# A change to a kernel

A Trainium2 kernel in raw Bass. Each change is traced through the code before it is run; then its result is given, and at the end why.

## The inputs

From the reference program:

~~~python
kernel_name = 'mk_xattn_seq_d1_seqx_r4_95ed9b'
~~~

The reference program's inputs, by name, type and shape:

~~~text
x: float32 [4, 512, 512]
ctx_2048: float32 [4, 512, 512]
mask_BxS2_bf1: bool [4, 512]
L0_xattn_ln1_w: float32 [512]
L0_xattn_ln1_b: float32 [512]
L0_xattn_q_w: float32 [512, 512]
L0_xattn_q_b: float32 [512]
L0_xattn_k_w: float32 [512, 512]
L0_xattn_k_b: float32 [512]
L0_xattn_v_w: float32 [512, 512]
L0_xattn_v_b: float32 [512]
L0_xattn_cproj_w: float32 [512, 512]
L0_xattn_cproj_b: float32 [512]
L0_xattn_ln2_w: float32 [512]
L0_xattn_ln2_b: float32 [512]
L0_xattn_fc_w: float32 [512, 2048]
L0_xattn_fc_b: float32 [2048]
L0_xattn_proj_w: float32 [2048, 512]
L0_xattn_proj_b: float32 [512]
~~~

## The kernel

This version passes the check below. Parts that the changes do not touch are left out, as marked.

~~~python
import concourse.bass as bass
from concourse import mybir
from contextlib import ExitStack
def cross_attention_block(nc: bass.Bass, x, ctxT, mask, vecs, q_w, k_w, v_w, c_w, c_b, fc_w, pj_w, pj_b, out):
    F32 = mybir.dt.float32
    R = mybir.dt.float32r
    U8 = mybir.dt.uint8
    ALU = mybir.AluOpType
    ACT = mybir.ActivationFunctionType
    AX = mybir.AxisListType
    B = 4
    SCALE = 1.0 / float(32 ** 0.5)
    EPS = 1e-5
    NS = 16
    NF = 16
    NI = 4 * NS
    NJ = B * NF
    ctx = ExitStack()
    with ctx:
        def sb(name, shape, dt):
            return ctx.enter_context(nc.sbuf_tensor(name, shape, dt))
        BIG = sb("BIG", [128, 24576], R)
        with nc.sbuf_tensor("WK", [128, 8192], R) as WK:
            pass
        with nc.sbuf_tensor("Pt", [128, 6, 2, 512], F32) as Pt, nc.sbuf_tensor("HN", [128, 4, 512], F32) as HN:
            pass
        SLX = sb("SLX", [128, 8192], R)
# ... lines 28 to 35 stand in the diff
        R0 = sb("R0", [128, 4, 512], F32)
        R1 = sb("R1", [128, 4, 512], F32)
        R2 = sb("R2", [128, 4, 512], F32)
        FU = sb("FU", [128, 2, 512], F32)
# ... lines 40 to 43 left out
        vec = cols[:, 0:28].rearrange("p (v k) -> p v k", k=4)
# ... lines 45 to 50 left out
        mx = sb("mx", [128, 2, 16], F32)
        rc = sb("rc", [128, 16], F32)
        mT = sb("mT", [16, 128], R)
        def part(base, off, k):
            return base[:, off:off + 2048].rearrange("p (k n) -> p k n", k=k)
        WV = [part(BIG, i * 2048, 4) for i in range(2)]
        WKQ = [part(WK, i * 2048, 4) for i in range(4)]
        CT = [[part(BIG, 4096 + (2 * i + s) * 2048, 4) for s in range(2)] for i in range(2)]
        XT = [[part(BIG, 12288 + (2 * i + s) * 2048, 4) for s in range(2)] for i in range(2)]
        QK = [BIG[:, 20480 + i * 1024:20480 + (i + 1) * 1024].rearrange("p (s n) -> p s n", s=2) for i in range(4)]
        WC = [part(BIG, 20480 + i * 2048, 4) for i in range(2)]
        STK = [[part(BIG, 4096 * i + s * 2048, 4) for s in range(2)] for i in (1, 3, 2)]
        AT = [part(BIG, 16384 + s * 2048, 4) for s in range(2)]
        YT = [YT0, YT1]
        LN = [HN, R0, R0, R0]
# ... lines 66 to 71 left out
        def bank(i):
            return ps[i // 2][:, i % 2, :]
        qs = nc.dram_tensor("qs", (NS, 2, 4, 32, 512), F32, kind="Internal").ap()
        ks = nc.dram_tensor("ks", (NS, 2, 4, 32, 512), F32, kind="Internal").ap()
        hd = nc.dram_tensor("hd", (16, 128, 512), F32, kind="Internal").ap()
# ... lines 77 to 79 left out
        cv = ctxT.rearrange("b (k p) n -> b p k n", p=128)
# ... lines 81 to 84 left out
        RAW_X = [(3, 0), (2, 1), (0, 2), (2, 2)]
# ... lines 86 to 99 stand in the diff
            for h in range(parts):
                S[f"d_raw{i}{h}"] = ctx.enter_context(nc.semaphore(f"s_d_raw{i}{h}"))
        class Lane:
# ... lines 103 to 105 left out
            def wait_ge(self, name, n):
# ... lines 107 to 152 stand in the diff
            if hp and m >= 27:
                return "v_ac", m - 26
            return "g_ac", 2 * m + hp + 1 if m < 27 else m + 28
# ... lines 156 to 164 left out
        def _(eng):
# ... lines 166 to 170 left out
            def store_qk(b, g, which):
                kq = 8 * b + g + (4 if which else 0)
                n = kq % 4
                scr = (ks, qs)[which]
                for h, done in ((0, "a_qh"), (1, "v_ql")):
                    sp.wait_ge(done, kq + 1)
                    eng.dma_start(scr[4 * b + g, h].rearrange("j d t -> (j d) t"),
                                  QK[n][:, h, :].bitcast(F32)).then_inc(S[f"d_qk{n}"], 16)
            def load_stack(s):
                n = s % 3
# ... lines 181 to 187 stand in the diff
                else:
                    sp.wait_ge("p_ra", last_s2(s - 3))
                sp.wait_ge(f"d_qk{s % 4}", 32 * (2 * (s // 4) + 2))
                sp.wait_ge("d_mk", 16)
# ... lines 192 to 196 left out
                    "o (a t) -> o a t", a=1).broadcast_to([1, 4, 512])).then_inc(sem, 16)
# ... lines 198 to 203 stand in the diff
                    sp.wait_ge("p_pv", 48)
                else:
                    sp.wait_ge(*lows(f - 2))
                eng.dma_start(RW[:, n, 0:512].rearrange("p (k n) -> p k n", k=4),
                              kp(fc_w)[:, :, f * 128:(f + 1) * 128]).then_inc(S[f"d_w{n}"], 16)
# ... lines 209 to 215 stand in the diff
                    sp.wait_ge("p_ym", 4 * (b - 1))
                for c in range(4):
                    sp.wait_ge(f"d_hd{c}", 16 * (b + 1))
                    eng.dma_start(LN[b][:, c, :], hd[4 * b + c]).then_inc(S[f"d_h{c}"], 16)
# ... lines 220 to 234 left out
            sp.wait_ge("v_lo", 9)
            sp.wait_ge("g_lo", 1)
            load_raw(2, xv[1], 2)
# ... lines 238 to 243 stand in the diff
                    load_stack(0)
                if b == 0:
                    sp.wait_ge("p_tr", 4)
                    load_raw(3, cv[2], 2)
# ... lines 248 to 263 left out
            for i in range(NI):
                s, kc = divmod(i, 4)
                b = i // 16
                if kc == 0 and s >= 1 and s + 2 < NS:
                    load_stack(s + 2)
                for m in range(4):
# ... lines 270 to 287 stand in the diff
                    load_slab(1)
                if i in SLABS:
                    load_slab(SLABS.index(i) + 2)
            sp.wait_ge("g_xc", 16)
            eng.dma_start(cbt[:, :], pj_b.partition_broadcast(128)).then_inc(S["d_pb"], 16)
            load_slab(6)
            for i in range(NJ + 1):
                b, f = divmod(i, NF)
                if i >= 1 and f == 0:
                    for c in range(4):
                        sp.wait_ge("v_o", 4 * (b - 1) + c + 1)
# ... lines 299 to 305 stand in the diff
                if i == 9:
# ... lines 307 to 320 left out
        def _(eng):
            pe = Lane(eng)
            def mm3(outp, a, b, first, last):
# ... lines 324 to 350 stand in the diff
                    if which:
                        pe.wait_ge("v_hi", 5)
                        if h:
                            pe.wait_ge("a_hi", 7)
# ... lines 355 to 357 left out
                    else:
                        pe.wait_ge("a_hi", 5 + h)
                        if h:
# ... lines 361 to 373 stand in the diff
                pe.wait_ge("cst", 2)
                pe.wait_ge("v_nm", 4 * (b + 1))
                for k in range(4):
                    if b:
                        pe.wait_ge("v_fu", 4 * (b - 1) + k + 1)
                    for c in range(4):
# ... lines 380 to 416 stand in the diff
                s, kc = divmod(i, 4)
                b, g = divmod(s, 4)
                pe.wait_ge("a_ra", RA[("s2", i, 3)] + 1)
                pe.wait_ge("a_v", 4 * (b + 1))
                if kc == 0:
# ... lines 422 to 432 stand in the diff
                i = 4 * s + kc
                pe.wait_ge("cst", 3)
                pe.wait_ge(*added(i, 0))
                pe.wait_ge(*added(i, 1))
                if kc == 1:
# ... lines 438 to 444 stand in the diff
            def cproj(b, c, outp):
                pe.wait_ge("v_wc", 4)
                pe.wait_ge("a_ah", 4 * b + 4)
                pe.wait_ge("g_al", 4 * b + 4)
                for k in range(4):
                    ins = mm3(outp, [a[:, k, c * 128:(c + 1) * 128] for a in AT], [w[:, k, :] for w in WC], k == 0, k == 3)
                return ins
            def y_turn(b, k, bk):
                for c in range(4):
                    ins = eng.transpose(bk[:, c * 128:(c + 1) * 128], LN[b][:, c, k * 128:(k + 1) * 128], ident[:, :])
                return ins
            def fc(i):
# ... lines 457 to 466 left out
                for k in range(4):
                    ins = mm3(bank(4 + i % 2), [sl[h][:, k * 128:(k + 1) * 128] for h in range(2)],
                              [Y[:, h, k, :] for h in range(2)], k == 0, k == 3)
                ins.then_inc(S["p_fc"], 1)
            def pj(i):
# ... lines 472 to 474 left out
                for c in range(4):
                    if f == 0:
                        if b:
                            pe.wait_ge("v_o", 4 * (b - 1) + c + 1)
                        else:
                            pe.wait_ge("a_ra", NA)
# ... lines 481 to 504 stand in the diff
                    if b == 3 and g == 2:
                        turn_maxima(0)
                    proj_T(b, g, 1)
# ... lines 508 to 542 stand in the diff
                if i < NJ:
# ... lines 544 to 548 left out
                if 2 <= i < 6:
                    if i < 4:
# ... lines 551 to 563 stand in the diff
        @block.scalar
        def _(eng):
            act = Lane(eng)
# ... lines 567 to 573 stand in the diff
                                   ACT.Copy).then_inc(S["a_hi"], 1)
            def x_high(b):
                for k in range(4):
                    act.wait_ge("v_fu", 4 * b + k + 1)
# ... lines 578 to 607 stand in the diff
                act.wait_ge("v_at", s + 1)
# ... lines 609 to 618 stand in the diff
                if s:
                    act.wait_ge("v_at", s)
# ... lines 621 to 626 stand in the diff
                g = HN[:, n, :] if i < 12 else R1[:, n, :]
                act.wait_ge("p_fc", i + 1)
# ... lines 629 to 639 left out
            for h in range(2):
                act.wait_ge(f"d_raw2{h}", 16)
                eng.activation(WKQ[0][:, 2 * h:2 * h + 2, :], raw[2][:, 2 * h:2 * h + 2, :], ACT.Copy).then_inc(S["a_hi"], 1)
# ... lines 643 to 651 stand in the diff
                    qk_high(b, g, 0)
# ... lines 653 to 656 left out
                for g in range(4):
                    if b == 3 and g == 2:
                        copy_maxima(0)
# ... lines 660 to 669 stand in the diff
                    turn = MAXIMA[4 * i + m][1]
                    if turn is not None:
# ... lines 672 to 683 stand in the diff
                    act.wait_ge("d_wc", 16)
                    for n in range(4):
                        act.wait_ge(f"d_qk{n}", 256)
# ... lines 687 to 702 left out
        def _(eng):
            dve = Lane(eng)
            def statistics(src, slot, n, c):
                eng.bn_stats(st[:, c, :], src[:, c, :]).then_inc(S["v_bn"], 1)
# ... lines 707 to 712 left out
            def norm(src, slot, n, c):
                dve.wait_ge("g_rs", n + 1)
                eng.tensor_scalar(src[:, c, :], src[:, c, :], mv[:, slot, c, 0:1], rs[:, slot, c:c + 1],
                                  ALU.subtract, ALU.mult).then_inc(S["v_nm"], 1)
            def x_norm(b):
# ... lines 718 to 722 left out
                for c in range(4):
                    norm(raw[i], b % 2, b, c)
            def x_affine(b):
                dve.wait_ge("d_vec", 16)
# ... lines 727 to 733 stand in the diff
                        dve.wait_ge("g_xl", 4 * (b - 1) + k + 1)
                    eng.tensor_scalar(R2[:, k, :], bank(k), vec[:, 0, k:k + 1], vec[:, 1, k:k + 1],
# ... lines 736 to 756 stand in the diff
            def divide_b(s):
# ... lines 758 to 762 left out
            def divide_c(s):
# ... lines 764 to 767 left out
                eng.tensor_tensor(R1[:, 3, :], R1[:, 0, :], R1[:, 2, :], ALU.mult).then_inc(S["v_at"], 1)
            def split_slab(f):
                sl = slab(f)
# ... lines 771 to 777 stand in the diff
                    dve.wait_ge("p_ra", NA)
                else:
                    dve.wait_ge("p_pv", NI)
# ... lines 781 to 794 left out
                eng.tensor_copy(WV[0][:, h:h + 1, :], raw[0][:, h:h + 1, :]).then_inc(S["v_hi"], 1)
# ... lines 796 to 809 left out
            eng.tensor_scalar(mf, R2[0:4, 0, 0:128].bitcast(U8), 1.0, None, ALU.subtract).then_inc(S["v_mf"], 1)
            dve.wait_ge("v_mf", 1)
            eng.tensor_scalar(mf, mf, 2.0 ** 127, None, ALU.mult).then_inc(S["v_mf"], 1)
# ... lines 813 to 821 stand in the diff
                    if b == 0 and g == 2:
                        x_affine(0)
# ... lines 824 to 831 stand in the diff
                    qk_low(b, g, 1)
# ... lines 833 to 857 stand in the diff
                    r = (2 * i + 1) % 6
# ... lines 859 to 883 stand in the diff
            split_slab(5)
            for i in range(NJ + 1):
                b, f = divmod(i, NF)
# ... lines 887 to 910 left out
                    eng.tensor_tensor(R2[:, c, :], bank(6 + i % 2), R2[:, c, :], ALU.add).then_inc(S["v_cp"], 1)
# ... lines 912 to 930 left out
        def _(eng):
            pool = Lane(eng)
            def low(dst, src, high, name):
                eng.tensor_tensor(dst, src, high.bitcast(F32), ALU.subtract).then_inc(S[name], 1)
# ... lines 935 to 937 left out
                eng.tensor_tensor(rs[:, slot, :], ve[:, slot, :], mh[:, :], ALU.pow).then_inc(S["g_rs"], 1)
# ... lines 939 to 942 left out
            def ctx_low(b):
                i = RAW_C[b][0]
                for h in range(2):
# ... lines 946 to 951 stand in the diff
            def y_low(b, k):
                pool.wait_ge("a_xh", 16 + 4 * b + k + 1)
                low(YT[b % 2][:, 1, k, :], FU[:, k % 2, :], YT[b % 2][:, 0, k, :], "g_xl")
# ... lines 955 to 976 left out
            for b in (2, 3):
# ... lines 978 to 986 stand in the diff
                        pool.wait_ge("a_ra", RA[("s2", i, 2 * hp + 1)] + 1)
                        if i == 1:
                            pool.wait_ge("p_tr", 16)
                        else:
                            pool.wait_ge("p_sm", i // 2)
                        eng.tensor_tensor(R0[:, 2 * hp:2 * hp + 2, :], Pt[:, (r - 2) % 6, :, :], Pt[:, r, :, :],
# ... lines 993 to 1008 stand in the diff
            slab_low(5)
            for i in range(NJ):
                b, f = divmod(i, NF)
# ... lines 1012 to 1021 left out
                        eng.tensor_tensor(R2[:, c, :], R2[:, c, :], cbt[:, :], ALU.add).then_inc(S["g_hb"], 1)
# ... lines 1023 to 1030 left out
def kernel(**inputs):
# ... lines 1032 to 1043 left out
    for n, a in data.items():
        a = _np.ascontiguousarray(a)
        arrays[f"in_{n}"] = a
        args.append(nc.dram_tensor(f"in_{n}", a.shape, _mybir.dt.from_np(a.dtype), kind="ExternalInput").ap())
    args.append(nc.dram_tensor("out_0", (4, 512, 512), _mybir.dt.float32, kind="ExternalOutput").ap())
# ... lines 1049 to 1051 left out
~~~

## The check

Each version is built for the chip and then run in the instruction-level simulator with its race detector on. The run must end, and the outputs must be finite and agree with the reference within bounds. A version can fail by a data race, a semaphore race, a deadlock, NaN or inf, wrong values, a read of memory that it has not written, or a refusal by the build. The simulator fills memory that was never written with NaN and refuses most reads of bytes that still belong to an earlier tile.

## Change 1, to the kernel above

~~~diff
--- before.py
+++ after.py
@@ -28,8 +28,11 @@
         with nc.sbuf_tensor("RAWY", [128, 2, 4, 512], F32) as RAWY:
             pass
         YT0 = sb("YT0", [128, 2, 4, 512], R)
-        with nc.sbuf_tensor("V", [128, 16, 512], F32) as V:
-            pass
+        with nc.sbuf_tensor("V", [128, 2, 4, 512], F32) as V:
+            with nc.sbuf_tensor("CF", [128, 2, 4, 512], F32) as CF:
+                pass
+            with nc.sbuf_tensor("CV", [128, 2, 4, 512], R) as CV:
+                pass
         RW = sb("RW", [128, 2, 1024], F32)
         YT1 = sb("YT1", [128, 2, 4, 512], R)
         HR = sb("HR", [128, 2, 2, 512], R)
@@ -86,14 +89,14 @@
         RAW_C = [(1, 0), (1, 1), (3, 1), (1, 2)]
         S = {}
         for name in ("cst",
-                     "p_pj", "p_tr", "p_ra", "p_rb", "p_pv", "p_sm", "p_cp", "p_ym", "p_fc", "p_pr",
-                     "a_hi", "a_v", "a_qh", "a_xh", "a_ra", "a_pv", "a_ab", "a_ah", "a_wc", "a_g",
+                     "p_pj", "p_un", "p_tr", "p_ra", "p_rb", "p_pv", "p_sm", "p_cp", "p_ym", "p_fc", "p_pr",
+                     "a_hi", "a_cv", "a_v", "a_qh", "a_xh", "a_ra", "a_pv", "a_ab", "a_ah", "a_wc", "a_g",
                      "v_hi", "v_lo", "v_bn", "v_ag", "v_ve", "v_nm", "v_mf", "v_fu", "v_ql", "v_rb", "v_t1", "v_rc",
                      "v_t2", "v_at", "v_wc", "v_ac", "v_sh", "v_sl", "v_hh", "v_hl", "v_o", "v_cp",
-                     "g_rs", "g_lo", "g_xl", "g_ac", "g_al", "g_xc", "g_sl", "g_hb",
+                     "g_rs", "g_lo", "g_cv", "g_xl", "g_ac", "g_al", "g_xc", "g_sl", "g_hb",
                      "d_vec", "d_m8", "d_mk", "d_on", "d_cb", "d_pb", "d_wc", "d_m"):
             S[name] = ctx.enter_context(nc.semaphore("s_" + name))
-        for name, n in (("d_st", 3), ("d_qk", 4), ("d_xr", 4), ("d_hd", 4), ("d_h", 4), ("d_hb", 4), ("d_o", 4), ("d_w", 2)):
+        for name, n in (("d_st", 3), ("d_qk", 4), ("d_xr", 4), ("d_hd", 4), ("d_h", 4), ("d_hb", 4), ("d_o", 4), ("d_cv", 4), ("d_w", 2)):
             for i in range(n):
                 S[f"{name}{i}"] = ctx.enter_context(nc.semaphore(f"s_{name}{i}"))
         for i, parts in enumerate((4, 4, 2, 2)):
@@ -107,46 +110,73 @@
                 if self.met.get(name, 0) < n:
                     self.eng.wait_ge(S[name], n)
                     self.met[name] = n
-        def evicted(u):
-            b, n = divmod(u, 12)
+        def product_no(b, n):
+            return n if b == 0 else 8 * b + n
+        def made(b, n):
+            return "p_pj", product_no(b, n) + 1
+        def evicted(b, n):
             return ("a_v", 4 * b + n + 1) if n < 4 else ("v_ql", 8 * b + n - 3)
-        def proj_bank(u):
-            return 4 + (u + 1) % 4 if u < 44 else 6 + (u + 1) % 2
+        BESIDE = {}
+        for b in range(3):
+            for c in range(4):
+                BESIDE[16 * b + (2, 10, 11, 12)[c]] = ("v", b + 1, c)
+                BESIDE[16 * (b + 1) + (4, 6, 8, 9)[c]] = ("c", b, c)
+        UNITS = [BESIDE[i] for i in range(NI) if i in BESIDE]
+        YT_STEPS = (43, 45, 47, 49)
+        def ready(u):
+            return "p_un", UNITS.index(u) + 1
+        def left(u):
+            kind, b, c = u
+            return ("a_v" if kind == "v" else "v_cp", 4 * b + c + 1)
         def plan_maxima():
             rows, done, due = [], 24, []
-            for s in range(NS):
-                for kc in range(4):
-                    for _ in range(4):
-                        tile = None
-                        if done < 16 * NS and (done < 16 * (s + 2) or kc >= 2):
-                            tile = done
-                            done += 1
-                        due = [(q, n - 1) for q, n in due]
-                        turn = None
-                        if due and due[0][1] == 0:
-                            turn = due.pop(0)[0]
-                        if tile is not None and tile % 16 == 15:
-                            due.append((tile // 16, 4))
-                        rows.append((tile, turn))
+            for _ in range(4 * NI):
+                tile = done if done < 16 * NS else None
+                done += 1
+                due = [(q, n - 1) for q, n in due]
+                turn = due.pop(0)[0] if due and due[0][1] == 0 else None
+                if tile is not None and tile % 16 == 15:
+                    due.append((tile // 16, 4))
+                rows.append((tile, turn))
             return rows
         MAXIMA = plan_maxima()
-        def plan_rings():
-            a, b = {("mt", 0): 0}, {("s1", n): n for n in range(24)}
+        def plan_psum():
+            place, last, a, b = {}, {}, {}, {}
+            def put(key, bk, release):
+                place[key] = (bk, last.get(bk))
+                last[bk] = release
+            def ring_a(key, late):
+                put(key, (3, 4, 5)[len(a) % 3] if late else 3 + len(a) % 2, ("a_ra", len(a) + 1))
+                a[key] = len(a)
+            def ring_b(key):
+                put(key, len(b) % 3, ("v_rb", len(b) + 1))
+                b[key] = len(b)
+            for bt in range(B):
+                for n in range(0 if bt == 0 else 4, 12):
+                    u = product_no(bt, n)
+                    put((bt, n), 4 + (u + 1) % 4 if u < 32 else 6 + (u + 1) % 2, evicted(bt, n))
+            for k in range(4):
+                last[k] = ("v_fu", 12 + k + 1)
+            for n in range(24):
+                ring_b(("s1", n))
+            ring_a(("mt", 0), False)
+            place["pv"], place["sm"] = last[6], last[7]
             for i in range(NI):
+                late = i >= 58
+                if i in BESIDE:
+                    put(BESIDE[i], 5, left(BESIDE[i]))
                 for j in range(4):
-                    a[("s2", i, j)] = len(a)
-                    for m in ((), (0, 1), (2,), (3,))[j]:
-                        tile, turn = MAXIMA[4 * i + m]
-                        if tile is not None:
-                            b[("s1", tile)] = len(b)
-                        if turn is not None:
-                            a[("mt", turn)] = len(a)
-                    if j == 2 and i >= 20 and 5 <= i % 16 < 9:
-                        b[("cp", i // 16 - 1, i % 16 - 5)] = len(b)
-                if i in (40, 44, 48, 52):
-                    b[("yt", (i - 40) // 4)] = len(b)
-            return a, b
-        RA, RB = plan_rings()
+                    ring_a(("s2", i, j), late)
+                for m in range(4):
+                    tile, turn = MAXIMA[4 * i + m]
+                    if m == 3 and i in YT_STEPS:
+                        ring_b(("yt", YT_STEPS.index(i)))
+                    if tile is not None:
+                        ring_b(("s1", tile))
+                    if turn is not None:
+                        ring_a(("mt", turn), late)
+            return place, a, b
+        PSUM, RA, RB = plan_psum()
         NA, NB = len(RA), len(RB)
         def added(i, hp):
             m = i // 2
@@ -181,7 +211,7 @@
                 sem = S[f"d_st{n}"]
                 qd, kd = STK[n][0].bitcast(F32), STK[n][1].bitcast(F32)
                 if s < 3:
-                    sp.wait_ge("p_pj", (32, 36, 44)[s])
+                    sp.wait_ge(*made(*((2, 7), (2, 11), (3, 7))[s]))
                     sp.wait_ge("d_on", 16)
                     for row in (qd[96:97], kd[97:98]):
                         eng.dma_start(row, on.rearrange("(o a) t -> o a t", a=1).broadcast_to([1, 4, 512])).then_inc(sem, 16)
@@ -198,6 +228,11 @@
             def store_max(q):
                 sp.wait_ge("a_ra", RA[("mt", q)] + 1)
                 eng.dma_start(STK[q % 3][0].bitcast(F32)[97:98, :, :], mT[:, :].bitcast(F32)).then_inc(S["d_m"], 16)
+            def load_context(b):
+                if b > 1:
+                    sp.wait_ge(*ready(("v", b - 1, 3)))
+                for k in range(4):
+                    eng.dma_start(CF[:, 1, k, :], cv[b][:, k, :]).then_inc(S[f"d_cv{k}"], 16)
             def load_slab(f):
                 n = f % 2
                 if f < 2:
@@ -209,7 +244,7 @@
                 eng.dma_start(RW[:, n, 512:1024], pj_w[f * 128:(f + 1) * 128, :]).then_inc(S[f"d_w{n}"], 16)
             def ln2_load(b):
                 if b == 0:
-                    sp.wait_ge("p_pj", 48)
+                    sp.wait_ge(*made(3, 11))
                 elif b == 1:
                     sp.wait_ge("p_sm", 2 * NS)
                 else:
@@ -238,6 +273,7 @@
             for b in range(B):
                 if b == 3:
                     load_stack(1)
+                    load_context(1)
                 for g in range(4):
                     store_qk(b, g, 0)
                 if b == 2:
@@ -270,18 +306,20 @@
                     turn = MAXIMA[4 * i + m][1]
                     if turn is not None:
                         store_max(turn)
-                    if m == 2 and i >= 20 and 5 <= i % 16 < 9:
-                        c = i % 16 - 5
-                        sp.wait_ge("v_rb", RB[("cp", b - 1, c)] + 1)
-                        eng.dma_start(hd[4 * (b - 1) + c], R2[:, c, :]).then_inc(S[f"d_hd{c}"], 16)
-                if i % 16 == 8:
+                if i - 1 in BESIDE and BESIDE[i - 1][0] == "c":
+                    u = BESIDE[i - 1]
+                    sp.wait_ge(*left(u))
+                    eng.dma_start(hd[4 * u[1] + u[2]], R2[:, u[2], :]).then_inc(S[f"d_hd{u[2]}"], 16)
+                if i in (13, 29):
+                    load_context(b + 2)
+                if i % 16 == 11:
                     for c in range(4):
                         if b == 0:
                             sp.wait_ge("v_wc", c + 1)
                         else:
                             sp.wait_ge(f"d_hd{c}", 16 * b)
                         eng.dma_start(R2[:, c, :], xv[b][:, c, :]).then_inc(S[f"d_xr{c}"], 16)
-                if i == 24:
+                if i == 28:
                     ln2_load(0)
                 if i == 48:
                     load_slab(0)
@@ -299,7 +337,7 @@
                         eng.dma_start(ov[4 * (b - 1) + c], R2[:, c, :]).then_inc(S[f"d_o{c}"], 16)
                 if 2 <= i < 6:
                     c = i - 2
-                    sp.wait_ge("v_cp", c + 1)
+                    sp.wait_ge("v_cp", 12 + c + 1)
                     eng.dma_start(hd[12 + c], R2[:, c, :]).then_inc(S[f"d_hd{c}"], 16)
                 if 1 <= i < 9:
                     load_slab(i + 6)
@@ -324,27 +362,37 @@
                 eng.matmul(outp, a[0], b[0], start=first, stop=False)
                 eng.matmul(outp, a[1], b[0], start=False, stop=False)
                 return eng.matmul(outp, a[0], b[1], start=False, stop=last)
-            def proj_V(b, cs):
-                for h in range(4 if b == 0 else 2):
-                    m = 1 if b == 0 else 2
-                    if b == 0:
-                        pe.wait_ge("v_hi", h + 1)
-                        pe.wait_ge("a_hi", h + 1)
-                        pe.wait_ge("v_lo", 2 * h + 2)
-                    else:
-                        pe.wait_ge("a_hi", 6 + 2 * b + h)
-                        pe.wait_ge("g_lo", 2 + 2 * b + h)
-                    for c in cs:
-                        u = 12 * b + c
-                        if h == 0 and u >= 4:
-                            pe.wait_ge(*evicted(u - 4))
-                        for k in range(m * h, m * h + m):
-                            ins = mm3(bank(proj_bank(u)), [a[:, k, c * 128:(c + 1) * 128] for a in CT[b % 2]],
-                                      [w[:, k, :] for w in WV], k == 0, k == 3)
-                        if k == 3:
+            def psum(key):
+                bk, before = PSUM[key]
+                if before:
+                    pe.wait_ge(*before)
+                return bank(bk)
+            def first_V():
+                for h in range(4):
+                    pe.wait_ge("v_hi", h + 1)
+                    pe.wait_ge("a_hi", h + 1)
+                    pe.wait_ge("v_lo", 2 * h + 2)
+                    for c in range(4):
+                        ins = mm3(psum((0, c)), [a[:, h, c * 128:(c + 1) * 128] for a in CT[0]],
+                                  [w[:, h, :] for w in WV], h == 0, h == 3)
+                        if h == 3:
                             ins.then_inc(S["p_pj"], 1)
+            def product(u, k):
+                kind, b, c = u
+                outp = psum(u) if k == 0 else bank(PSUM[u][0])
+                cols_c = slice(c * 128, (c + 1) * 128)
+                if kind == "v":
+                    pe.wait_ge("g_cv", 4 * b + k - 3)
+                    ins = mm3(outp, [CV[:, h, k, cols_c] for h in range(2)], [w[:, k, :] for w in WV], k == 0, k == 3)
+                else:
+                    pe.wait_ge("v_wc", k + 1)
+                    pe.wait_ge("a_ah", 4 * b + k + 1)
+                    pe.wait_ge("g_al", 4 * b + k + 1)
+                    ins = mm3(outp, [a[:, k, cols_c] for a in AT], [w[:, k, :] for w in WC], k == 0, k == 3)
+                if k == 3:
+                    ins.then_inc(S["p_un"], 1)
             def proj_T(b, g, which):
-                u = 12 * b + (8 if which else 4) + g
+                u = (b, (8 if which else 4) + g)
                 wt = WKQ[2 * which:2 * which + 2]
                 acts = XT[b % 2] if which else CT[b % 2]
                 for h in range(2):
@@ -361,13 +409,9 @@
                             pe.wait_ge("v_lo", 9)
                         else:
                             pe.wait_ge("g_lo", 1)
-                    if h == 0:
-                        if u >= 44:
-                            pe.wait_ge(*evicted((42, 41, 44, 45)[u - 44]))
-                        else:
-                            pe.wait_ge(*evicted(u - 4))
+                    outp = psum(u)
                     for k in (2 * h, 2 * h + 1):
-                        ins = mm3(bank(proj_bank(u)), [w[:, k, g * 128:(g + 1) * 128] for w in wt],
+                        ins = mm3(outp, [w[:, k, g * 128:(g + 1) * 128] for w in wt],
                                   [a[:, k, :] for a in acts], k == 0, k == 3)
                 ins.then_inc(S["p_pj"], 1)
             def x_turn(b):
@@ -380,37 +424,25 @@
                         ins = eng.transpose(bank(k)[:, c * 128:(c + 1) * 128],
                                             raw[RAW_X[b][0]][:, c, k * 128:(k + 1) * 128], ident[:, :])
                     ins.then_inc(S["p_tr"], 1)
-            def ring_a(place):
-                if place >= 3:
-                    pe.wait_ge("a_ra", place - 2)
-                elif place:
-                    pe.wait_ge(*evicted(43))
-                return bank(3 + place % 3)
-            def ring_b(place):
-                if place >= 3:
-                    pe.wait_ge("v_rb", place - 2)
-                else:
-                    pe.wait_ge("v_fu", 13 + place)
-                return bank(place % 3)
             def s1(tile):
                 s, n = divmod(tile, 16)
                 qc, j = divmod(n, 4)
                 Q_, K_ = STK[s % 3]
                 pe.wait_ge(f"d_st{s % 3}", stacked(s))
-                bk = ring_b(RB[("s1", tile)])
+                bk = psum(("s1", tile))
                 eng.matmul(bk, Q_[0:97, j, qc * 128:(qc + 1) * 128], K_[0:97, j, :],
                            start=True, stop=True).then_inc(S["p_rb"], 1)
             def turn_maxima(q):
                 pe.wait_ge("cst", 2)
                 pe.wait_ge("v_rb", RB[("s1", 16 * q + 15)] + 1)
-                bk = ring_a(RA[("mt", q)])
+                bk = psum(("mt", q))
                 eng.transpose(bk[0:16, 0:128], mx[:, q % 2, :], ident[:, :]).then_inc(S["p_ra"], 1)
             def s2(i, j):
                 s, kc = divmod(i, 4)
                 Q_, K_ = STK[s % 3]
                 pe.wait_ge(f"d_st{s % 3}", stacked(s))
                 pe.wait_ge("d_m", 16 * (s + 1))
-                bk = ring_a(RA[("s2", i, j)])
+                bk = psum(("s2", i, j))
                 eng.matmul(bk, K_[0:98, j, kc * 128:(kc + 1) * 128], Q_[0:98, j, :],
                            start=True, stop=True).then_inc(S["p_ra"], 1)
             def pv(i):
@@ -422,11 +454,11 @@
                     if s:
                         pe.wait_ge("a_pv", s)
                     else:
-                        pe.wait_ge(*evicted(47))
+                        pe.wait_ge(*PSUM["pv"])
                 for j in range(4):
                     r = (2 * i + j // 2) % 6
                     c = (4 * g + j) * 32
-                    ins = eng.matmul(bank(6)[32 * j:32 * j + 32, :], V[:, 4 * b + kc, c:c + 32], Pt[:, r, j % 2, :],
+                    ins = eng.matmul(bank(6)[32 * j:32 * j + 32, :], V[:, b % 2, kc, c:c + 32], Pt[:, r, j % 2, :],
                                      start=kc == 0, stop=kc == 3)
                 ins.then_inc(S["p_pv"], 1)
             def sums(s, kc):
@@ -438,7 +470,7 @@
                     if s:
                         pe.wait_ge("v_t1", s)
                     else:
-                        pe.wait_ge(*evicted(46))
+                        pe.wait_ge(*PSUM["sm"])
                 for j in range(4):
                     ins = eng.matmul(bank(7)[32 * j:32 * j + 32, :], ones[:, :], R0[:, j, :], start=kc == 1, stop=kc == 3)
                 ins.then_inc(S["p_sm"], 1)
@@ -481,24 +513,15 @@
                             pe.wait_ge("v_rb", NB)
                     mm3(bank(c), [HR[:, i % 2, h, c * 128:(c + 1) * 128] for h in range(2)], [sl[2], sl[3]],
                         f == 0, f == NF - 1).then_inc(S["p_pr"], 1)
+            first_V()
             for b in range(B):
-                if b == 0:
-                    proj_V(0, range(4))
-                elif b < 3:
-                    proj_V(b, range(2))
-                    proj_V(b, range(2, 4))
-                else:
-                    for c in range(4):
-                        proj_V(b, [c])
-                        s1(2 * c)
-                        s1(2 * c + 1)
                 for g in range(4):
                     if b == 0 and g == 2:
                         x_turn(0)
                     proj_T(b, g, 0)
                     if b == 3:
-                        s1(8 + 2 * g)
-                        s1(9 + 2 * g)
+                        for n in range(3):
+                            s1(3 * g + n)
                 if 0 < b < 3:
                     x_turn(b + 1)
                 for g in range(4):
@@ -508,35 +531,36 @@
                     if b == 0 and g == 1:
                         x_turn(1)
                     if b == 3:
-                        s1(16 + 2 * g)
-                        s1(17 + 2 * g)
+                        for n in range(3):
+                            s1(12 + 3 * g + n)
             for i in range(NI):
                 s, kc = divmod(i, 4)
-                b = i // 16
+                u = BESIDE.get(i)
                 s2(i, 0)
                 s2(i, 1)
+                if u:
+                    product(u, 0)
                 for m in range(4):
-                    if m >= 2:
-                        s2(i, m)
+                    if m in (1, 2):
+                        s2(i, m + 1)
+                    if m == 3 and i in YT_STEPS:
+                        k = YT_STEPS.index(i)
+                        pe.wait_ge("v_nm", 20)
+                        y_turn(0, k, psum(("yt", k))).then_inc(S["p_rb"], 1)
                     tile, turn = MAXIMA[4 * i + m]
                     if tile is not None:
                         s1(tile)
                     if turn is not None:
                         turn_maxima(turn)
-                    if m == 2 and kc == 1 and i >= 5:
-                        sums(s - 1, 3)
-                    if m == 2 and i >= 20 and 5 <= i % 16 < 9:
-                        bk = ring_b(RB[("cp", b - 1, i % 16 - 5)])
-                        cproj(b - 1, i % 16 - 5, bk).then_inc(S["p_rb"], 1)
-                if kc == 3:
-                    sums(s, 1)
-                if i >= 1:
-                    pv(i - 1)
-                if i in (40, 44, 48, 52):
-                    k = (i - 40) // 4
-                    pe.wait_ge("v_nm", 20)
-                    bk = ring_b(RB[("yt", k)])
-                    y_turn(0, k, bk).then_inc(S["p_rb"], 1)
+                    if m == 0 and i:
+                        pv(i - 1)
+                    if m == 2:
+                        if kc == 3:
+                            sums(s, 1)
+                        if kc == 1 and s:
+                            sums(s - 1, 3)
+                    if u and m < 3:
+                        product(u, m + 1)
             pv(NI - 1)
             for i in range(NJ + 1):
                 b, f = divmod(i, NF)
@@ -551,13 +575,13 @@
                         pe.wait_ge("a_pv", NS)
                         pe.wait_ge("v_t1", NS)
                     else:
-                        pe.wait_ge("v_cp", i - 3)
+                        pe.wait_ge("v_cp", 12 + i - 3)
                     cproj(3, i - 2, bank(6 + i % 2)).then_inc(S["p_cp"], 1)
                 if i < NJ and b + 1 < B and 11 <= f < 15:
                     k = f - 11
                     pe.wait_ge("v_nm", 16 + 4 * (b + 1) + 4)
                     if b == 0 and k < 2:
-                        pe.wait_ge("v_cp", 4 - k)
+                        pe.wait_ge("v_cp", 12 + 4 - k)
                     else:
                         pe.wait_ge("v_fu", 16 + 4 * b + k - 1)
                     y_turn(b + 1, k, bank(6 + f % 2)).then_inc(S["p_ym"], 1)
@@ -567,7 +591,7 @@
             def split_ctx(b):
                 i, n = RAW_C[b]
                 if b >= 2:
-                    act.wait_ge("p_pj", 12 * (b - 2) + 8)
+                    act.wait_ge(*made(b - 2, 7))
                 for h in range(2):
                     act.wait_ge(f"d_raw{i}{h}", 16 * (n + 1))
                     eng.activation(CT[b % 2][0][:, 2 * h:2 * h + 2, :], raw[i][:, 2 * h:2 * h + 2, :],
@@ -578,30 +602,30 @@
                     eng.activation(XT[b % 2][0][:, k, :], R2[:, k, :], ACT.Copy).then_inc(S["a_xh"], 1)
             def qk_high(b, g, which):
                 kq = 8 * b + 4 * which + g
-                u = 12 * b + 4 + 4 * which + g
+                u = (b, 4 + 4 * which + g)
                 n = kq % 4
                 act.wait_ge("d_vec", 16)
-                act.wait_ge("p_pj", u + 1)
+                act.wait_ge(*made(*u))
                 if kq >= 4:
                     act.wait_ge(f"d_qk{n}", 32 * (kq // 4))
-                eng.activation(QK[n][:, 0, :], bank(proj_bank(u)), ACT.Identity,
+                eng.activation(QK[n][:, 0, :], bank(PSUM[u][0]), ACT.Identity,
                                bias=vec[:, 3 - which, g:g + 1]).then_inc(S["a_qh"], 1)
             def copy_maxima(q):
                 place = RA[("mt", q)]
                 act.wait_ge("p_ra", place + 1)
                 if q:
                     act.wait_ge("d_m", 16 * q)
-                eng.activation(mT[:, :], bank(3 + place % 3)[0:16, 0:128], ACT.Copy, scale=-1.0).then_inc(S["a_ra"], 1)
+                eng.activation(mT[:, :], bank(PSUM[("mt", q)][0])[0:16, 0:128], ACT.Copy, scale=-1.0).then_inc(S["a_ra"], 1)
             def exp(i, j):
                 r = (2 * i + j // 2) % 6
                 place = RA[("s2", i, j)]
                 act.wait_ge("p_ra", place + 1)
                 if i < 3:
-                    act.wait_ge("p_pj", 48)
+                    act.wait_ge(*made(3, 11))
                 else:
                     act.wait_ge("p_pv", i - 2)
                     act.wait_ge(*added(i - 3, j // 2))
-                eng.activation(Pt[:, r, j % 2, :], bank(3 + place % 3), ACT.Exp, scale=SCALE).then_inc(S["a_ra"], 1)
+                eng.activation(Pt[:, r, j % 2, :], bank(PSUM[("s2", i, j)][0]), ACT.Exp, scale=SCALE).then_inc(S["a_ra"], 1)
             def split_out(s):
                 b, g = divmod(s, 4)
                 ta = R1[:, 3, :]
@@ -609,10 +633,7 @@
                 eng.activation(ta, ta, ACT.Identity, bias=vec[:, 4, g:g + 1]).then_inc(S["a_ab"], 1)
                 act.wait_ge("a_ab", s + 1)
                 if g == 0:
-                    if b:
-                        act.wait_ge("p_rb", RB[("cp", b - 1, 3)] + 1)
-                    else:
-                        act.wait_ge("p_pj", 48)
+                    act.wait_ge(*(ready(("c", b - 1, 3)) if b else made(3, 11)))
                 eng.activation(AT[0][:, g, :], ta, ACT.Copy).then_inc(S["a_ah"], 1)
             def copy_pv(s):
                 act.wait_ge("p_pv", 4 * s + 4)
@@ -621,6 +642,15 @@
                 else:
                     act.wait_ge("g_lo", 7)
                 eng.activation(R1[:, 0, :], bank(6), ACT.Copy).then_inc(S["a_pv"], 1)
+            def copy_v(u):
+                kind, b, c = u
+                act.wait_ge(*ready(u))
+                if b >= 2:
+                    act.wait_ge("p_pv", 16 * (b - 1))
+                eng.activation(V[:, b % 2, c, :], bank(PSUM[u][0]), ACT.Copy).then_inc(S["a_v"], 1)
+            def context_high(b, k):
+                act.wait_ge(f"d_cv{k}", 16 * b)
+                eng.activation(CV[:, 0, k, :], CF[:, 1, k, :], ACT.Copy).then_inc(S["a_cv"], 1)
             def gelu(i):
                 b, f = divmod(i, NF)
                 n = i % 2
@@ -643,9 +673,9 @@
             act.wait_ge("d_raw01", 32)
             eng.activation(WKQ[2][:, 2:4, :], raw[0][:, 2:4, :], ACT.Copy).then_inc(S["a_hi"], 1)
             for b in range(B):
-                for c in range(4):
-                    act.wait_ge("p_pj", 12 * b + c + 1)
-                    eng.activation(V[:, 4 * b + c, :], bank(proj_bank(12 * b + c)), ACT.Copy).then_inc(S["a_v"], 1)
+                for c in range(4 if b == 0 else 0):
+                    act.wait_ge(*made(0, c))
+                    eng.activation(V[:, 0, c, :], bank(PSUM[(0, c)][0]), ACT.Copy).then_inc(S["a_v"], 1)
                 for g in range(4):
                     if b == 0 and g == 2:
                         x_high(0)
@@ -660,10 +690,16 @@
                     qk_high(b, g, 1)
                     if b == 0 and g == 1:
                         x_high(1)
+            for k in range(4):
+                context_high(1, k)
             for i in range(NI):
                 s, kc = divmod(i, 4)
                 exp(i, 0)
                 exp(i, 1)
+                if i - 1 in BESIDE and BESIDE[i - 1][0] == "v":
+                    copy_v(BESIDE[i - 1])
+                if kc == 0 and s:
+                    copy_pv(s - 1)
                 for m in range(4):
                     if m >= 2:
                         exp(i, m)
@@ -672,12 +708,13 @@
                         copy_maxima(turn)
                 if i >= 5 and kc == 3 and (s - 1) % 4:
                     split_out(s - 1)
-                if i >= 5 and kc == 0 and (s - 2) % 4 == 0:
+                if i >= 5 and kc == 2 and (s - 2) % 4 == 0:
                     split_out(s - 2)
-                if i >= 1 and (i - 1) % 4 == 3:
-                    copy_pv((i - 1) // 4)
-                if i in (40, 44, 48, 52):
-                    k = (i - 40) // 4
+                if i in (14, 15, 30, 31):
+                    for k in (0, 1) if i % 2 == 0 else (2, 3):
+                        context_high(i // 16 + 2, k)
+                if i in YT_STEPS:
+                    k = YT_STEPS.index(i)
                     act.wait_ge("v_rb", RB[("yt", k)] + 1)
                     eng.activation(YT0[:, 0, k, :], FU[:, k % 2, :], ACT.Copy).then_inc(S["a_xh"], 1)
                 if 1 <= i <= 4:
@@ -727,7 +764,7 @@
                 if b == 0:
                     dve.wait_ge("d_mk", 16)
                 if b >= 2:
-                    dve.wait_ge("p_pj", 12 * (b - 2) + 12)
+                    dve.wait_ge(*made(b - 2, 11))
                 for k in range(4):
                     dve.wait_ge("p_tr", 4 * b + k + 1)
                     if b:
@@ -736,21 +773,25 @@
                                       ALU.mult, ALU.add).then_inc(S["v_fu"], 1)
             def qk_low(b, g, which):
                 kq = 8 * b + 4 * which + g
-                u = 12 * b + 4 + 4 * which + g
+                u = (b, 4 + 4 * which + g)
                 dve.wait_ge("d_vec", 16)
                 dve.wait_ge("a_qh", kq + 1)
                 eng.scalar_tensor_tensor(
-                    out=QK[kq % 4][:, 1, :], in0=bank(proj_bank(u)), scalar=vec[:, 3 - which, g:g + 1],
+                    out=QK[kq % 4][:, 1, :], in0=bank(PSUM[u][0]), scalar=vec[:, 3 - which, g:g + 1],
                     in1=QK[kq % 4][:, 0, :].bitcast(F32), op0=ALU.add, op1=ALU.subtract).then_inc(S["v_ql"], 1)
             def maximum(tile):
                 s, n = divmod(tile, 16)
                 qc, j = divmod(n, 4)
-                place = RB[("s1", tile)]
-                dve.wait_ge("p_rb", place + 1)
+                dve.wait_ge("p_rb", RB[("s1", tile)] + 1)
                 if s >= 2:
                     dve.wait_ge("p_ra", RA[("mt", s - 2)] + 1)
-                eng.tensor_reduce(mx[:, s % 2, 4 * j + qc:4 * j + qc + 1], bank(place % 3),
+                eng.tensor_reduce(mx[:, s % 2, 4 * j + qc:4 * j + qc + 1], bank(PSUM[("s1", tile)][0]),
                                   AX.X, ALU.max).then_inc(S["v_rb"], 1)
+            def residual(u):
+                kind, b, c = u
+                dve.wait_ge(*ready(u))
+                dve.wait_ge("g_xc", 4 * b + c + 1)
+                eng.tensor_tensor(R2[:, c, :], bank(PSUM[u][0]), R2[:, c, :], ALU.add).then_inc(S["v_cp"], 1)
             def divide_a(s):
                 dve.wait_ge("p_sm", 2 * s + 2)
                 eng.transpose(R1[:, 1, :], bank(7)).then_inc(S["v_t1"], 1)
@@ -771,7 +812,7 @@
                 n = f % 2
                 dve.wait_ge(f"d_w{n}", 32 * (f // 2 + 1))
                 if f < 2:
-                    dve.wait_ge("p_pj", 48)
+                    dve.wait_ge(*ready(("v", 3, 3)))
                 elif f < 4:
                     dve.wait_ge("p_ra", last_s2(13))
                 elif f < 6:
@@ -813,9 +854,6 @@
             dve.wait_ge("d_raw00", 32)
             eng.tensor_copy(WKQ[2][:, 0:2, :], raw[0][:, 0:2, :]).then_inc(S["v_hi"], 1)
             for b in range(B):
-                if b == 3:
-                    for tile in range(8):
-                        maximum(tile)
                 if 0 < b < 3:
                     x_norm(b + 1)
                 for g in range(4):
@@ -824,8 +862,8 @@
                         x_norm(1)
                     qk_low(b, g, 0)
                     if b == 3:
-                        maximum(8 + 2 * g)
-                        maximum(9 + 2 * g)
+                        for n in range(3):
+                            maximum(3 * g + n)
                 if 0 < b < 3:
                     x_affine(b + 1)
                 for g in range(4):
@@ -833,25 +871,28 @@
                     if b == 0 and g == 1:
                         x_affine(1)
                     if b == 3:
-                        maximum(16 + 2 * g)
-                        maximum(17 + 2 * g)
+                        for n in range(3):
+                            maximum(12 + 3 * g + n)
             for i in range(NI):
                 s, kc = divmod(i, 4)
                 b = i // 16
                 for m in range(4):
                     tile = MAXIMA[4 * i + m][0]
+                    if m == 3 and i in YT_STEPS:
+                        k = YT_STEPS.index(i)
+                        dve.wait_ge("p_rb", RB[("yt", k)] + 1)
+                        if k >= 2:
+                            dve.wait_ge("g_xl", 16 + k - 1)
+                        eng.tensor_scalar(FU[:, k % 2, :], bank(PSUM[("yt", k)][0]), vec[:, 5, k:k + 1], vec[:, 6, k:k + 1],
+                                          ALU.mult, ALU.add).then_inc(S["v_rb"], 1)
                     if tile is not None:
                         maximum(tile)
+                    if m == 0 and i - 1 in BESIDE and BESIDE[i - 1][0] == "c":
+                        residual(BESIDE[i - 1])
                     if m == 1 and i >= 5 and kc == 2:
                         divide_a(s - 1)
                     if m == 1 and i >= 5 and kc == 3:
                         divide_c(s - 1)
-                    if m == 2 and i >= 20 and 5 <= i % 16 < 9:
-                        c = i % 16 - 5
-                        place = RB[("cp", b - 1, c)]
-                        dve.wait_ge("p_rb", place + 1)
-                        dve.wait_ge("g_xc", 4 * (b - 1) + c + 1)
-                        eng.tensor_tensor(R2[:, c, :], bank(place % 3), R2[:, c, :], ALU.add).then_inc(S["v_rb"], 1)
                 if i >= 5 and kc == 2:
                     divide_b(s - 1)
                 if i >= 54 and kc % 2:
@@ -859,25 +900,17 @@
                     dve.wait_ge("a_ra", RA[("s2", i, 3)] + 1)
                     dve.wait_ge("p_sm", i // 2)
                     eng.tensor_tensor(R0[:, 2:4, :], Pt[:, (r - 2) % 6, :, :], Pt[:, r, :, :], ALU.add).then_inc(S["v_ac"], 1)
-                if i in (40, 44, 48, 52):
-                    k = (i - 40) // 4
-                    place = RB[("yt", k)]
-                    dve.wait_ge("p_rb", place + 1)
-                    if k >= 2:
-                        dve.wait_ge("g_xl", 16 + k - 1)
-                    eng.tensor_scalar(FU[:, k % 2, :], bank(place % 3), vec[:, 5, k:k + 1], vec[:, 6, k:k + 1],
-                                      ALU.mult, ALU.add).then_inc(S["v_rb"], 1)
                 if 1 <= i <= 4:
                     dve.wait_ge("a_wc", i)
                     eng.tensor_tensor(WC[1][:, i - 1, :], R2[:, i - 1, :], WC[0][:, i - 1, :].bitcast(F32),
                                       ALU.subtract).then_inc(S["v_wc"], 1)
-                if 26 <= i < 30:
-                    dve.wait_ge(f"d_h{i - 26}", 16)
-                    statistics(HN, 0, 4, i - 26)
-                if i == 30:
+                if 30 <= i < 34:
+                    dve.wait_ge(f"d_h{i - 30}", 16)
+                    statistics(HN, 0, 4, i - 30)
+                if i == 34:
                     variances(0, 4)
-                if 31 <= i < 39 and i % 2:
-                    norm(HN, 0, 4, (i - 31) // 2)
+                if i in (36, 38, 40, 42):
+                    norm(HN, 0, 4, (i - 36) // 2)
                 if i in SLABS:
                     split_slab(SLABS.index(i))
             split_slab(4)
@@ -946,6 +979,9 @@
                     pool.wait_ge("a_hi", 6 + 2 * b + h)
                     low(CT[b % 2][1][:, 2 * h:2 * h + 2, :], raw[i][:, 2 * h:2 * h + 2, :],
                         CT[b % 2][0][:, 2 * h:2 * h + 2, :], "g_lo")
+            def context_low(b, k):
+                pool.wait_ge("a_cv", 4 * b + k - 3)
+                low(CV[:, 1, k, :], CF[:, 1, k, :], CV[:, 0, k, :], "g_cv")
             def out_low(s):
                 pool.wait_ge("a_ah", s + 1)
                 low(AT[1][:, s % 4, :], R1[:, 3, :], AT[0][:, s % 4, :], "g_al")
@@ -978,9 +1014,14 @@
                 root(b % 2, b)
                 ctx_low(b)
                 x_low(b)
+            for k in range(4):
+                context_low(1, k)
             for i in range(NI):
                 s, kc = divmod(i, 4)
                 b = i // 16
+                if i in (15, 31):
+                    context_low(b + 2, 0)
+                    context_low(b + 2, 1)
                 if kc % 2:
                     for hp in range(2 if i < 54 else 1):
                         r = (2 * i + hp) % 6
@@ -993,16 +1034,19 @@
                                           ALU.add).then_inc(S["g_ac"], 1)
                 if i >= 5 and kc == 3 and (s - 1) % 4:
                     out_low(s - 1)
-                if i >= 5 and kc == 0 and (s - 2) % 4 == 0:
+                if i >= 5 and kc == 2 and (s - 2) % 4 == 0:
                     out_low(s - 2)
-                if i in (40, 44, 48, 52):
-                    y_low(0, (i - 40) // 4)
-                if 10 <= i % 16 < 14:
-                    c = i % 16 - 10
+                if i in (16, 32):
+                    context_low(b + 1, 2)
+                    context_low(b + 1, 3)
+                if i in YT_STEPS:
+                    y_low(0, YT_STEPS.index(i))
+                if 12 <= i % 16:
+                    c = i % 16 - 12
                     pool.wait_ge("d_cb", 16)
                     pool.wait_ge(f"d_xr{c}", 16 * (b + 1))
                     eng.tensor_tensor(R2[:, c, :], R2[:, c, :], cbt[:, :], ALU.add).then_inc(S["g_xc"], 1)
-                if i == 30:
+                if i == 34:
                     root(0, 4)
                 if i in SLABS[:2]:
                     slab_low(SLABS.index(i))
~~~

### Trace

1. The hunks in order.
- Allocation: V shrinks to `[128, 2, 4, 512]`. CF and CV are opened one after the other inside it, and RW, YT1 and HR follow at V's address.
- Semaphores: adds `p_un`, `a_cv`, `g_cv`, `d_cv0..3`.
- Plans: `product_no`, `made`, `evicted`, `BESIDE`, `UNITS`, `ready`, `left`, `plan_maxima`, `plan_psum` (bank and release per key).
- SP: `load_stack` waits, `load_context`, `ln2_load`, head stores driven by `left(u)`, `v_cp` thresholds raised by 12.
- PE: `psum`, `first_V`, `product`, `proj_T`, rings, `pv` with `V[:, b % 2, kc, ...]`, new prelude and main loop.
- ACT: `split_ctx`, `copy_v`, `context_high`, moved `copy_pv` and `split_out`.
- DVE: `residual`, yt work moved into the m loop, shifted statistics.
- Pool: `context_low`, shifted `out_low`, `g_xc` and root.

2. Space and overlap. V is 2*4*512*4 = 16384 bytes per partition; CF and CV are 16384 each. CF closes before CV opens, so both start 16 KiB past V: 32 KiB in all, the old V's size. RW (8 KiB), YT1 (16 KiB) and HR (8 KiB) cover V[:,0], V[:,1] plus CV[:,0], and CV[:,1].
Does CF overwrite CV? Only `CF[:, 1, k, :]` is used, which is CV[:,1]. ACT reads it into CV[:,0], then Pool, after `pool.wait_ge("a_cv", 4 * b + k - 3)`, subtracts in place. That closes.

3. Are the V slots reused safely? V[:,0] takes batch 2 over batch 0: `copy_v` waits `p_pv` 16*(2-1) = 16, so all reads of batch 0 are finished. Batch 3 waits for 32, which covers batch 1. RW overlays V[:,0], and `load_slab` for the first slabs has `sp.wait_ge("p_pv", 48)`, past batch 2.

4. Context reloads. `load_context(2)` at i = 13 waits for `ready(("v", 1, 3))`, the unit of i = 12, before rewriting CF. `context_high(2, k)` waits `d_cv{k}` 32, so it inherits that order. Pool's batch 2 lows wait a_cv 5 to 8, and the PE's product waits g_cv 5 to 8. The counts match, and each DMA semaphore has one load in flight.

5. Product numbering. Batch 0 makes 0..11; later batches make 8b+n, n from 4, ending at 35. Old waits 32, 36 and 44 become (2,7), (2,11) and (3,7), the last K or Q read of CT[0], XT[0] and CT[1]. These are the same areas that the stacks overlay. `split_ctx` waits for the K products of b-2, and batch 0's V products precede those on the PE.

6. Ring A order. `plan_psum` puts all four s2 of a step before the turn. Could a turn come earlier in the real order? Tile 24+r; tile 31 is at r = 7, and its turn falls due at r = 11, so m = 3, i = 2. Repeats every 16 rows keep m = 3. The PE has issued s2(i,3) at m = 2, and ACT runs exp(i,3) before the copy at m = 3. Places agree. The last turn is r = 235, i = 58, where both sides use the late rule.

7. Prelude of batch 3. s1 tiles 0..11 follow the K products and 12..23 the Q products. `turn_maxima(0)` at g = 2 needs tile 15, issued at g = 1. DVE takes the maxima in the same order behind `qk_low`. Nothing here waits backwards.

8. Bank 5. BESIDE keys are v: 2, 10, 11, 12 (batch 1), 18, 26, 27, 28, 34, 42, 43, 44; c: 20, 22, 24, 25, 36, 38, 40, 41, 52, 54, 56, 57. Each unit takes bank 5 and waits for `left` of the unit before. For adjacent v units, say 10 and 11: the PE at i = 11 issues s2(11,0), s2(11,1), then product(u11,0), which waits a_v from `copy_v(u10)`. ACT runs that right after exp(11,0) and exp(11,1), which of the PE's work of step 11 need only those two s2. No cycle.

9. Adjacent c units, 24 and 25. Can unit 25 get bank 5?
Unit 24 is ("c", 0, 2), so its release is ("v_cp", 3). At i = 25 the PE runs `s2(i, 0)`, `s2(i, 1)`, then `product(u, 0)`, where `psum(u)` waits v_cp >= 3. Only afterwards does the m loop begin with `s1(tile)`.
The tile at row 4*25+0 = 100 is 24+100 = 124, which is below 256 and so not None.
`v_cp` 3 comes only from `residual(("c", 0, 2))`. DVE reaches it at i = 25, m = 0 (i - 1 = 24), but the lines there are `maximum(tile)` first and then `residual(BESIDE[i - 1])`. `maximum(124)` waits `p_rb` >= RB+1 = 125; the yt places start only at i = 43, so 125 is s1(124) itself.

10. Does anything else supply those counts? s1(124) stands behind product(u25,0) in the PE's stream; the PE's sequencer cannot pass a wait. No other printed line before this point raises v_cp: the later uses with 12 added belong to the MLP loop. p_rb's other producer, `y_turn` in YT_STEPS, is also later on the PE. `Lane.met` skips only a wait already met, and neither value was waited for before. So PE waits for DVE's residual, and DVE waits for PE's s1(124).

11. Was the spacing safe earlier? Unit 20: residual at i = 21, next unit at 22, so the PE at 21 has no product and issues s1 freely. Unit 22: residual at 23, next at 24. Only 24 to 25 (and 25 to 26, by the same argument) closes the loop. The first meeting is i = 25, and it is independent of timing.

12. Other places, briefly. `residual` waits g_xc 4b+c+1, and Pool adds the bias at i = 12..15 of the same batch, well before. The xr load at i%16 == 11 follows the hd stores of the previous batch. No earlier refusal or race shows in the printed lines. The Trainium skill describes engines as independent instruction streams that synchronise only through semaphores, so nothing breaks this cycle.

13. The fault weighed: a certain cyclic wait at step i = 25 between PE (v_cp >= 3) and DVE (p_rb >= 125). Other accesses examined are ordered. The forecast is that the run stops there and never ends.

Verdict before the run: it deadlocks (chance of passing: 3 in 100).

### Result

The version failed with a data race.

~~~text
RaceCondition: Single-core race (core 0)
READ(BIG) without proper synchronization with prior op WRITE(BIG) which is Pool instruction #19, but this READ is only synchronized with Pool instructions through #18.
Prior Instruction I-7712 :  PL TensorTensor wait:S[s_a_hi]>=8 out=[dt.float32r@BIG_set+10240:[[24576, 128], [1, 1024]]] in=[dt.float32@RAWY_set+2048:[[4096, 128], [1, 1024]], dt.float32@BIG_set+8192:[[24576, 128], [1, 1024]]] op=AluOpType.subtract  update:S[s_g_lo]++1
Current Instruction I-841 :  PE Matmult out=[dt.float32@ps2_set+512:[[1024, 128], [1, 512]]] in=[dt.float32r@BIG_set+10240:[[24576, 128], [1, 512]], dt.float32r@WK_set:[[8192, 128], [1, 128]]] start_tensor_calc=False stop_tensor_calc=False tile_size=(128, 128) tile_position=(0, 0) 
~~~

## Trying a fix

Pool writes BIG+10240, `CT[1][1]` columns k = 0, 1, under `a_hi` 8: `ctx_low(1)`, h = 0. The PE reads those bytes as the third matmul of `mm3` in `proj_T(1, 0, 0)` (WK offset 0, bank 5). Removing `proj_V` for b >= 1 removed the only printed waits on `a_hi` 6+2b+h and `g_lo` 2+2b+h, here 8 and 4; `proj_T` itself asks only for weights. Those waits belong in its K branch, for both halves of batches 1 to 3.

Steps 9 to 11 found a cycle that this race hides: at i = 25 the PE wants `v_cp` 3 before s1(124), while DVE wants `p_rb` 125 before that residual. The same slip stands at 26, 41, 42 and 57. `residual` must precede `maximum`.

~~~diff
--- before.py
+++ after.py
@@ -405,5 +405,7 @@
                         pe.wait_ge("g_xl", 4 * b + 2 + 2 * h)
                     else:
-                        pe.wait_ge("a_hi", 5 + h)
+                        pe.wait_ge("a_hi", 6 + 2 * b + h if b else 5 + h)
+                        if b:
+                            pe.wait_ge("g_lo", 2 + 2 * b + h)
                         if h:
                             pe.wait_ge("v_lo", 9)
@@ -886,8 +888,8 @@
                         eng.tensor_scalar(FU[:, k % 2, :], bank(PSUM[("yt", k)][0]), vec[:, 5, k:k + 1], vec[:, 6, k:k + 1],
                                           ALU.mult, ALU.add).then_inc(S["v_rb"], 1)
+                    if m == 0 and i - 1 in BESIDE and BESIDE[i - 1][0] == "c":
+                        residual(BESIDE[i - 1])
                     if tile is not None:
                         maximum(tile)
-                    if m == 0 and i - 1 in BESIDE and BESIDE[i - 1][0] == "c":
-                        residual(BESIDE[i - 1])
                     if m == 1 and i >= 5 and kc == 2:
                         divide_a(s - 1)
~~~

The K products again wait for both context halves, with the thresholds that the passing kernel used and at the same batch boundary, so no new backward wait should arise. The residual now waits only for the previous step's product and an earlier Pool bias, both ahead of the PE's wait, so bank 5 is released. No space or semaphore is added. The remaining risk is a further fault in the large change that the early race hid, perhaps in left-out lines. Chance of passing: 77 in 100.

The patched version passed the check.

The pass confirms the two hunks together, though not on a chip. The waits cure the race; neither hunk ran alone, so the cycle remains a finding from the code. Nothing of the change is given up.

Two corrections: Pool also has `pool.wait_ge("a_hi", 6 + 2 * b + h)`, so the removed waits were the only printed ones on the PE. `proj_T` asks for more than weights: `psum(u)` waits for its bank, and the Q branch waits on `g_xl`.

## Why change 1 failed

When a buffer is rewritten per batch, each engine's reads must be ordered after that batch's writes, here by waits whose counts grow with the batch. `proj_V` made both waits, on `a_hi` and `g_lo`, for the K products behind it on the PE's queue; `first_V` serves batch 0 only and `product` reads `CV`.

The Trainium skill's architecture overview orders engines by semaphores alone and calls unsynchronised access a real hazard, so a chip can read stale operands here too.

The trace in hindsight. Step 5 stopped short. Its counts are right, but it examined when `CT` may be overwritten ("`split_ctx` waits for the K products of b-2") and not when it may first be read. Step 1 did not list the waits that left with `proj_V`. Step 12's "No earlier refusal or race shows in the printed lines" is therefore false, and so is step 13's forecast that the run stops at i = 25, which rests on it. Setting the removed `g_lo` line against `proj_T`, whose printed K-branch counts do not grow with b, would have shown the gap before the main loop.

The cycle of steps 9 and 10 recounts correctly, but the failing run stopped at the race and did not test it. The patched version does not have it: at m == 0, `residual` now stands ahead of `maximum`. Step 11's "Only 24 to 25 (and 25 to 26, by the same argument)" omits 40 to 41, 41 to 42 and 56 to 57.

To carry over. When a block that ran first on an engine is removed or moved, list its waits and check that each later reader of the same buffer on that engine is still ordered after the writes that they waited for, for every loop index, and not only that the buffer's reuse is guarded.
